# A change to a kernel

A Trainium2 kernel in raw Bass. Each change is traced through the code before it is run; then its result is given, and at the end why.

## The inputs

The reference program's inputs, by name, type and shape:

~~~text
x: float32 [3125, 128]
src: int32 [103125]
dst: int32 [103125]
edge_type_8: int32 [103125]
edge_weight: float32 [103125]
L0_gnn_V: float32 [4, 128, 128]
L0_gnn_w_comp: float32 [8, 4]
L0_gnn_loop_w: float32 [128, 128]
L0_gnn_bias: float32 [128]
L0_gnn_ffn_w: float32 [128, 128]
L0_gnn_ffn_b: float32 [128]
L0_gnn_ln_g: float32 [128]
L0_gnn_ln_b: float32 [128]
L1_gnn_Wq1: float32 [128, 128]
L1_gnn_bq1: float32 [128]
L1_gnn_Wk1: float32 [128, 128]
L1_gnn_bk1: float32 [128]
L1_gnn_Wv1: float32 [128, 128]
L1_gnn_bv1: float32 [128]
L1_gnn_Ws1: float32 [128, 128]
L1_gnn_bs1: float32 [128]
L1_gnn_Wq2: float32 [128, 128]
L1_gnn_bq2: float32 [128]
L1_gnn_Wk2: float32 [128, 128]
L1_gnn_bk2: float32 [128]
L1_gnn_Wv2: float32 [128, 128]
L1_gnn_bv2: float32 [128]
L1_gnn_Ws2: float32 [128, 128]
L1_gnn_bs2: float32 [128]
~~~

## The kernel

This version passes the check below. Parts that the changes do not touch are left out, as marked.

~~~python
from contextlib import ExitStack
import concourse.bass as bass
from concourse import mybir
F32 = mybir.dt.float32
BF16 = mybir.dt.bfloat16
I32 = mybir.dt.int32
U32 = mybir.dt.uint32
ALU = mybir.AluOpType
ACT = mybir.ActivationFunctionType
AX = mybir.AxisListType
NODES, EDGES, D = 3125, 103125, 128
RELS, BASES = 8, 4
HEADS, HD = 2, 64
T = 25
# ... lines 15 to 21 stand in the diff
CW = 500
CH = 7
# ... lines 24 to 27 left out
def widths():
    return [min(CW, NODES - CW * j) for j in range(CH)]
class Steps:
    def __init__(self, eng, sem, done=0):
        self.eng, self.sem, self.done = eng, sem, done
    def __call__(self, ins):
        ins.then_inc(self.sem, 1)
        self.done = self.done + 1
        self.eng.wait_ge(self.sem, self.done)
# ... lines 37 to 44 left out
def wait(eng, sem, value):
    if not is_int(value) or value > 0:
        eng.wait_ge(sem, value)
def build(nc, a, out):
    ctx = ExitStack()
    with ctx:
# ... lines 51 to 53 left out
        m = {
# ... lines 55 to 58 left out
            "x1": dram("x1", (NODES, D), F32),
            "bias": dram("bias", (T, 128, NODES), F32),
        }
        kept = ExitStack()
        with kept:
            def sb(name, shape, dt):
                return kept.enter_context(nc.sbuf_tensor(name, shape, dt))
            m["eye"] = sb("eye", [128, 128], F32)
# ... lines 67 to 72 stand in the diff
                m["x"] = sb1("x_rows", [R, T, D], F32)
                m["h"] = sb1("h_rows", [R, T, D], F32)
# ... lines 75 to 87 left out
def prepare(nc, a, m):
    ctx = ExitStack()
    with ctx:
        def sb(name, shape, dt):
            return ctx.enter_context(nc.sbuf_tensor(name, shape, dt))
        def sem(name):
            return ctx.enter_context(nc.semaphore(name))
        x, xT, eye, ones, ps = m["x"], m["xT"], m["eye"], m["ones"], m["ps"]
# ... lines 96 to 102 stand in the diff
        ti = sb("type_int", [R, EC], I32)
        wf = sb("weight", [R, EC], F32)
        sf = sb("src_f", [R, EC], F32)
        df = sb("dst_f", [R, EC + SLOTS], F32)
        tf = sb("type_f", [R, EC], F32)
        cf = sb("chunk_f", [R, EC], F32)
        rec = sb("rec", [R, EC, 3], F32)
        srcs = sb("srcs", [R, EC, 2], F32)
        junk = sb("junk", [R, EC], F32)
        count = sb("count", [R, T + 4], F32)
        sizes = sb("sizes", [1, T], F32)
        large = sb("large", [1, 1], F32)
# ... lines 115 to 151 stand in the diff
        def _(pool):
            nc.gpsimd.iota(m["iota"][:, :], pattern=[[1, 128]], base=0, channel_multiplier=0,
                           allow_small_or_imprecise_dtypes=True).then_inc(const, 1)
            nc.gpsimd.memset(ones[:, :], 1.0).then_inc(const, 1)
# ... lines 156 to 161 stand in the diff
            pe.wait_ge(const, 3)
            for n, (g, k) in enumerate(groups):
                if n >= 2:
                    pe.wait_ge(xt_ok, n - 1)
# ... lines 166 to 183 stand in the diff
                act.wait_ge(xt_ps, n + 1)
                nc.scalar.copy(xT[:, g * R:(g + k) * R], ps[n % 2][:, 0:k * R]).then_inc(xt_ok, 1)
            for t in range(T):
# ... lines 187 to 193 stand in the diff
            V_ = nc.vector
            V_.memset(pad_rec[:, :, :], 0.0)
            V_.memset(count[:, :], 0.0)
# ... lines 197 to 212 stand in the diff
            for b in range(1, BASES):
                for r in range(RELS):
                    last = V_.scalar_tensor_tensor(W[:, r, :], V[:, b, :], comp[:, BASES * r + b:BASES * r + b + 1],
                                                   W[:, r, :], ALU.mult, ALU.add)
# ... lines 217 to 222 stand in the diff
            V_.scalar_tensor_tensor(rec[:, :, 0], tf[:, :], float(NODES), sf[:, :], ALU.mult, ALU.add)
            V_.tensor_copy(rec[:, :, 1], df[:, 0:EC])
            V_.tensor_copy(rec[:, :, 2], wf[:, :]).then_inc(rec_ok, 1)
            then(V_.tensor_scalar(cf[:, :], sf[:, :], 1.0 / R, -0.496, ALU.mult, ALU.add))
            then(V_.tensor_scalar_add(cf[:, :], cf[:, :], MAGIC))
            then(V_.tensor_scalar_add(cf[:, :], cf[:, :], -MAGIC))
            V_.tensor_copy(srcs[:, :, 1], cf[:, :])
            V_.scalar_tensor_tensor(srcs[:, :, 0], cf[:, :], -float(R), sf[:, :], ALU.mult, ALU.add).then_inc(src_ok, 1)
            v.wait_ge(cnt_ps, 1)
            V_.tensor_copy(m["starts"][:, :], ps[2][:, 0:T + 2])
            then(V_.tensor_copy(bad[:, :], ps[2][0:1, T + 2:T + 4]))
            then(V_.tensor_tensor(sizes[:, :], m["starts"][0:1, 1:T + 1], m["starts"][0:1, 0:T], ALU.subtract))
            then(V_.tensor_scalar(sizes[:, :], sizes[:, :], float(PAD), None, ALU.is_gt))
            then(V_.tensor_reduce(large[:, :], sizes[:, :], AX.X, ALU.add))
# ... lines 237 to 247 stand in the diff
        def sb(name, shape, dt):
            return ctx.enter_context(nc.sbuf_tensor(name, shape, dt))
        def sem(name):
            return ctx.enter_context(nc.semaphore(name))
        h, xT, eye, ones, iota, starts, ps = (m[k] for k in ("h", "xT", "eye", "ones", "iota", "starts", "ps"))
        G = sb("gathered", [128, 2, COLS, D + 1], F32)
        A = sb("dst_onehot", [128, 2, COLS, R], F32)
        win = [sb(f"window{i}", [128, COLS * 3], F32) for i in range(2)]
        widx = [sb(f"window_at{i}", [128, 1], U32) for i in range(2)]
        rel = [sb(f"rel_at{i}", [128, COLS], U32) for i in range(2)]
        ell = [sb(f"slots{i}", [64, 2, SLOTS * 2], F32) for i in range(2)]
# ... lines 259 to 261 left out
        dab = [sb(f"degree_ab{i}", [64, 2], F32) for i in range(2)]
        start = sb("tile_start", [64, 1], F32)
# ... lines 264 to 271 stand in the diff
        iob = sb("iota_b", [128, 128], BF16)
        L = sb("low_onehot", [128, PAIRS, R], BF16)
        H = sb("high_onehot", [128, PAIRS, 2 * T], BF16)
        CT = sb("countsT", [R, T, 2 * PAIRS], F32)
        bias = [sb(f"bias{i}", [128, NODES], F32) for i in range(2)]
        lns = [sb(f"ln{i}", [R, CW], F32) for i in range(2)]
# ... lines 278 to 284 stand in the diff
        ell_in = [sem("ell_in0"), sem("ell_in1")]
        out_ok = [sem("bias_out0"), sem("bias_out1")]
        xt_ok, agg, deg_ok, st_ok, eidx_ok = sem("xt_ok_m"), sem("agg"), sem("deg_ok"), sem("st_ok"), sem("eidx_ok")
        codes_ok, codes_ps, lh_ok = sem("codes_ok"), sem("codes_ps"), sem("lh_ok")
        c_ps, c_ok, t_ps, ln_ok, masked, bias_ok = (sem("c_ps"), sem("c_ok"), sem("t_ps"), sem("ln_ok"), sem("masked"),
                                                    sem("bias_ok"))
        WINDOW_AFTER, SLOTS_AFTER = COLS // 2, COLS - 6
# ... lines 292 to 295 left out
        def _(pool):
            nc.gpsimd.iota(lane[:, :], pattern=[[0, 1]], base=0, channel_multiplier=COLS,
                           allow_small_or_imprecise_dtypes=True).then_inc(gps, 1)
            nc.gpsimd.memset(tri[:, :, :], 1.0).then_inc(gps, 1)
            pool.wait_ge(gps, 2)
            for q in range(2):
                nc.gpsimd.affine_select(out=tri[:, q, :], in_=tri[:, q, :], compare_op=ALU.is_gt, fill=0.0,
                                        base=PAIRS * q, pattern=[[1, 64]], channel_multiplier=-1)
                nc.gpsimd.affine_select(out=tri[:, 2 + q, :], in_=tri[:, 2 + q, :], compare_op=ALU.is_equal, fill=0.0,
                                        base=PAIRS * q, pattern=[[1, 64]], channel_multiplier=-1).then_inc(gps, 1)
            pool.wait_ge(gps, 4)
            nc.gpsimd.memset(tri[:, 2, PAIRS:64], 0.0).then_inc(const, 1)
            settled = Steps(pool, gps, 4)
            def settle():
                pool.wait_ge(gps, settled.done)
# ... lines 311 to 328 left out
            def step(t, par):
                settled.done = 4 + (1 + 2 * min(t, T) + max(0, t - 1) if is_int(t) else t * 3)
                if inside(t):
# ... lines 332 to 335 left out
                    for j in range(COLS):
                        nc.gpsimd.indirect_dma_start(out=G[:, par, j, 0:D], out_offset=None, in_=m["rel_table"],
                                                     in_offset=bass.IndirectOffsetOnAxis(ap=rel[par][:, j:j + 1], axis=0)).then_inc(g_in[par], 16)
# ... lines 339 to 344 left out
            pool.wait_ge(const, 2)
            window(0, 0)
            pipeline_loop(pool, step)
# ... lines 348 to 355 stand in the diff
                if inside(v):
                    sp.wait_ge(bias_ok, (v + 1) * CH)
# ... lines 358 to 362 left out
        def _(v_):
# ... lines 364 to 372 left out
            V.engine_nop().then_inc(const, 1)
            V.tensor_copy(nodes[:, :], iota[:, 0:R]).then_inc(dve, 1)
            v_.wait_ge(dve, 1)
            v_.wait_ge(const, 2)
            def window_at(t, par):
                V.tensor_tensor(widx[par][:, :], starts[:, bass.ds(t, 1)], lane[:, :], ALU.add).then_inc(at_ok, 1)
# ... lines 379 to 425 left out
            def bias_rows(v, par, then):
                if not is_int(v) or v >= 2:
                    v_.wait_ge(out_ok[par], half(v, par) * 16)
                for j in range(CH):
                    n = v * CH + j
                    row = bias[par][0:R, CW * j:CW * j + cw[j]]
                    v_.wait_ge(ln_ok, n + 1)
                    V.tensor_scalar(row, psT[(par + j) % 2][0:R, 0:cw[j]], 0.0, NEG, ALU.is_equal, ALU.mult).then_inc(masked, 1)
                    v_.wait_ge(masked, n + 1)
                    V.tensor_tensor(row, row, lns[(par + j) % 2][:, 0:cw[j]], ALU.add).then_inc(bias_ok, 1)
# ... lines 436 to 449 left out
            window_at(1, 1)
            rows_at(0, 0)
# ... lines 452 to 458 stand in the diff
                if inside(v):
                    pe.wait_ge(codes_ok, v + 1)
# ... lines 461 to 464 left out
                if inside(u):
                    pe.wait_ge(xt_ok, u + 1)
# ... lines 467 to 502 left out
        def _(act):
            def step(t, par):
# ... lines 505 to 513 left out
                if inside(v):
                    if not is_int(v) or v >= 1:
                        act.wait_ge(t_ps, v * CH)
                    for j in range(CH):
                        act.wait_ge(c_ps, v * CH + j + 1)
                        k = pairs[j]
                        for q in range(2):
                            src = psC[(par + j) % 2][0:R, 0:2 * T * k].rearrange("p (i q c) -> p i q c", i=k, q=2)[:, :, q, :]
# ... lines 522 to 524 left out
                    for j in range(CH):
                        n = v * CH + j
                        act.wait_ge(t_ps, n + 1)
                        if not is_int(v) or n >= 2:
                            act.wait_ge(bias_ok, n - 1)
                        nc.scalar.activation(lns[(par + j) % 2][:, 0:cw[j]], psT[(par + j) % 2][0:R, 0:cw[j]], ACT.Ln,
                                             bias=tiny[0:R, :]).then_inc(ln_ok, 1)
            act.wait_ge(const, 2)
            pipeline_loop(act, step)
def message_any(nc, a, m):
    ctx = ExitStack()
    with ctx:
        def sb(name, shape, dt):
            return ctx.enter_context(nc.sbuf_tensor(f"{name}_any", shape, dt))
        def sem(name):
            return ctx.enter_context(nc.semaphore(f"{name}_any"))
        h, xT, ones, iota, ps = (m[k] for k in ("h", "xT", "ones", "iota", "ps"))
        edges = sb("edges", [128, BLOCKS, 3], F32)
        lohi = sb("lohi", [128, BLOCKS, 2], F32)
        srcs = sb("srcs", [128, BLOCKS, 1], F32)
# ... lines 545 to 549 left out
        B = sb("src_onehot", [128, NODES], BF16)
        every = sb("all_nodes", [128, NODES], F32)
# ... lines 552 to 564 stand in the diff
        CHAIN = 4 * BLOCKS + 3
        block = ctx.enter_context(nc.Block())
# ... lines 567 to 576 stand in the diff
            sp.wait_ge(z["stored"], 16 * (BLOCKS + 1))
            with sp.Fori(0, T) as t:
                with sp.Fori(0, BLOCKS) as b:
                    sp.wait_ge(z["summed"], t * SUMS + b + 1)
                    sp.dma_start(G[:, :], m["messages"][bass.ds(b, 1), :, :].rearrange("a p f -> (a p) f")).then_inc(z["m_in"], 16)
                sp.wait_ge(z["dve"], 1 + (t + 1) * CHAIN)
                sp.dma_start(m["bias"][bass.ds(t, 1), :, :].rearrange("a p n -> (a p) n"), rows[:, :]).then_inc(z["bias_out"], 16)
            sp.wait_ge(z["bias_out"], 16 * (T + 1))
        @block.gpsimd
        def _(pool):
            nc.gpsimd.iota(every[:, :], pattern=[[1, NODES]], base=0, channel_multiplier=0,
                           allow_small_or_imprecise_dtypes=True).then_inc(z["iota_ok"], 1)
            nc.gpsimd.memset(spare[:, :], 0.0).then_inc(z["settled"], 1)
            with pool.Fori(0, BLOCKS) as b:
                pool.wait_ge(z["at_ok"], b + 1)
                pool.wait_ge(z["settled"], b + 1)
                nc.gpsimd.tensor_tensor(spare[:, :], spare[:, :], spare[:, :], ALU.add).then_inc(z["settled"], 1)
                nc.gpsimd.indirect_dma_start(out=G[:, :], out_offset=None, in_=m["rel_table"],
                                             in_offset=bass.IndirectOffsetOnAxis(ap=at[:, :], axis=0)).then_inc(z["g_in"], 16)
        @block.scalar
        def _(act):
            with act.Fori(0, T) as t:
                act.wait_ge(z["dve"], 1 + t * CHAIN)
                nc.scalar.copy(xt[:, :], xT[:, bass.ds(t * R, R)]).then_inc(z["xt_ok"], 1)
                act.wait_ge(z["summed"], (t + 1) * SUMS)
                for j in range(CH):
                    last = nc.scalar.activation(lns[:, CW * j:CW * j + cw[j]], ps[j][0:R, 0:cw[j]], ACT.Ln, bias=tiny[0:R, :])
# ... lines 604 to 610 stand in the diff
                nc.tensor.matmul(ps[CH][0:R, 0:D], xt[:, :], loopw[:, :], start=True, stop=False)
                nc.tensor.matmul(ps[CH][0:R, 0:D], ones[0:1, 0:R], lbias[:, :], start=False, stop=False)
                for j in range(CH):
                    last = nc.tensor.matmul(ps[j][0:R, 0:cw[j]], zero[:, 0:R], zero[:, 0:cw[j]], start=True, stop=False)
                last.then_inc(z["summed"], 1)
                with pe.Fori(0, BLOCKS) as b:
# ... lines 617 to 620 left out
                    last.then_inc(z["summed"], 1)
# ... lines 622 to 624 left out
                last.then_inc(z["summed"], 1)
        @block.vector
        def _(v):
            V = nc.vector
            V.memset(tiny[:, :], 1.0e-37)
# ... lines 630 to 636 stand in the diff
            V.engine_nop().then_inc(z["bias_out"], 16)
            V.engine_nop().then_inc(z["stored"], 16)
            with v.Fori(0, BLOCKS) as b:
                v.wait_ge(z["stored"], (b + 1) * 16)
                V.tensor_copy(at[:, :], edges[:, bass.ds(b, 1), 0:1].rearrange("p a c -> p (a c)")).then_inc(z["at_ok"], 1)
            with v.Fori(0, T) as t:
                with v.Fori(0, BLOCKS) as b:
                    then = Steps(v, z["dve"], 1 + t * CHAIN + b * 4)
                    v.wait_ge(z["summed"], t * SUMS + b + 1)
# ... lines 646 to 650 left out
                    v.wait_ge(z["m_in"], (t * BLOCKS + b + 1) * 16)
                    then(V.tensor_scalar(G[:, :], G[:, :], cur[:, 2:3], None, ALU.mult))
                then = Steps(v, z["dve"], 1 + t * CHAIN + 4 * BLOCKS)
                v.wait_ge(z["summed"], (t + 1) * SUMS)
                v.wait_ge(z["ln_ok"], t + 1)
                v.wait_ge(z["bias_out"], 16 * (t + 1))
# ... lines 657 to 670 left out
def first_norms(nc, a, m):
    ctx = ExitStack()
    with ctx:
        def sb(name, shape, dt):
            return ctx.enter_context(nc.sbuf_tensor(name, shape, dt))
# ... lines 676 to 704 stand in the diff
            sp.wait_ge(kept, 16 * len(groups))
        @block.gpsimd
        def _(pool):
            nc.gpsimd.memset(half_power[:, :, :], -0.5).then_inc(rooted, 1)
            for n in range(2 * len(groups)):
                k = groups[n // 2][1]
                pool.wait_ge(asked, n + 1)
                pool.wait_ge(rooted, 1)
                nc.gpsimd.tensor_tensor(rstd[:, 0:k, :], rstd[:, 0:k, :], half_power[:, 0:k, :], ALU.pow).then_inc(rooted, 1)
        @block.tensor
        def _(pe):
            def turn_h(n):
                g, k = groups[n]
                if n >= 2:
                    pe.wait_ge(h_ok, n - 1)
                for i in range(k):
                    last = nc.tensor.transpose(ps[n % 2][:, i * R:(i + 1) * R], h[:, g + i, :], eye[0:R, 0:R])
                last.then_inc(h_ps, 1)
            def turn_x(n):
                g, k = groups[n]
                pe.wait_ge(x_ok, n + 1)
                if n >= 2:
                    pe.wait_ge(t_ok, n - 1)
                for i in range(k):
# ... lines 729 to 735 stand in the diff
                if n + 1 < len(groups):
                    turn_h(n + 1)
                pe.wait_ge(h_ok, n + 1)
                if n >= 2:
                    pe.wait_ge(y_ok, n - 1)
                for i in range(k):
                    to = ps[2 + n % 2][0:R, i * D:(i + 1) * D]
                    nc.tensor.matmul(to, ones[0:1, 0:R], ffnb[:, :], start=True, stop=False)
                    last = nc.tensor.matmul(to, hT[n % 2][:, i * R:(i + 1) * R], ffnT[:, :], start=False, stop=True)
                last.then_inc(y_ps, 1)
# ... lines 746 to 749 left out
        def _(act):
            def turn(n):
                g, k = groups[n]
                act.wait_ge(t_ps, n + 1)
                nc.scalar.copy(xT[:, g * R:(g + k) * R], ps[4 + n % 2][:, 0:k * R]).then_inc(t_ok, 1)
            act.wait_ge(f_ps, 1)
            nc.scalar.copy(ffnT[:, :], ps[6][:, 0:D]).then_inc(f_ok, 1)
            for n, (g, k) in enumerate(groups):
                act.wait_ge(h_ps, n + 1)
                if n >= 2:
                    act.wait_ge(y_ps, n - 1)
                nc.scalar.copy(hT[n % 2][:, 0:k * R], ps[n % 2][:, 0:k * R]).then_inc(h_ok, 1)
# ... lines 762 to 764 left out
                turn(n)
        @block.vector
# ... lines 767 to 773 stand in the diff
                v.wait_ge(y_ps, n + 1)
                V.tensor_tensor(b, ps[2 + n % 2][0:R, 0:k * D].rearrange("p (t f) -> p t f", f=D), xs, ALU.add).then_inc(y_ok, 1)
                v.wait_ge(y_ok, n + 1)
                then(norm_rows(V, then, b, b, stats, mean, rstd, k, 1.0e-8, asked, lambda: v.wait_ge(rooted, 2 * n + 2)))
                then(V.tensor_tensor(b, b, gain[:, :].unsqueeze(1).to_broadcast([R, k, D]), ALU.mult))
                then(V.tensor_tensor(b, b, shift[:, :].unsqueeze(1).to_broadcast([R, k, D]), ALU.add))
                then(V.tensor_tensor(b, b, xs, ALU.add))
                norm_rows(V, then, xs, b, stats, mean, rstd, k, 1.0e-5, asked,
                          lambda: v.wait_ge(rooted, 2 * n + 3)).then_inc(x_ok, 1)
                v.wait_ge(x_ok, n + 1)
def norm_rows(V, then, to, rows, stats, mean, rstd, k, eps, asked, root, spare=None):
    for i in range(k):
        last = V.bn_stats(stats[:, i, :], rows[:, i, :])
    then(last)
    if spare is not None:
        V.memset(spare, 0.0).then_inc(then.sem, 1)
        then.done = then.done + 1
    for i in range(k):
        last = V.bn_aggr(mean[:, i, :], stats[:, i, :])
    then(last)
    V.tensor_scalar_add(rstd[:, 0:k, :], mean[:, 0:k, 1:2], eps).then_inc(asked, 1)
    root()
    for i in range(k):
        last = V.tensor_scalar(to[:, i, :], rows[:, i, :], mean[:, i, 0:1], rstd[:, i, :], ALU.subtract, ALU.mult)
    return last
def conv(nc, a, m, layer, out):
    ctx = ExitStack()
    with ctx:
        def sb(name, shape, dt):
            return ctx.enter_context(nc.sbuf_tensor(f"{name}_l{layer}", shape, dt))
        def sem(name):
# ... lines 805 to 814 stand in the diff
        q_now = sb("q_tile", [128, R], F32)
        spare3 = sb("spare3", [R, 1], F32)
        qhi, qsmall, qrest = sb("q_hi", [128, 1, R], BF16), sb("q_mid_lo", [128, 2, R], BF16), sb("q_rest", [128, R], F32)
        krest = [sb(f"k_rest{i}", [128, CW], F32) for i in range(2)]
        vals = sb("values", [R, T, HEADS, HD + 1], F32)
        x_now = [sb(f"in_tile{i}", [128, R], F32) for i in range(2)]
        bias = [sb(f"bias_rows{i}", [128, NODES], F32) for i in range(2)]
# ... lines 822 to 824 left out
        top = sb("top", [R, HEADS], F32)
        neg = [sb(f"neg_max{i}", [R, HEADS], F32) for i in range(2)]
        den = sb("sum", [R, HEADS, 1], F32)
        rows = [sb(f"rows{i}", [R, 1, D], F32) for i in range(2)]
        x_old = [sb(f"x_rows{i}", [R, 1, D], F32) for i in range(2)]
        skip = sb("skip", [R, D], F32)
        OT = [sb(f"sumsT{i}", [HD + 1, HEADS, R], F32) for i in range(2)]
# ... lines 832 to 838 stand in the diff
        z = {n: sem(n) for n in names}
        b_in = [sem("b_in0"), sem("b_in1")]
        x_in = [sem("x_rows_in0"), sem("x_rows_in1")]
        out_ok = [sem("rows_out0"), sem("rows_out1")]
        groups = [(g, min(4, T - g)) for g in range(0, T, 4)]
        cw = widths()
        psS, psT, psO = ps[0:4], ps[4:6], ps[6:8]
# ... lines 846 to 852 stand in the diff
        EXP_AT = 3
        on_v = [sum(c < i for c in ON_V) for i in range(NT + 1)]
        block = ctx.enter_context(nc.Block())
        def chunk_out(eng, u, i):
            if i in ON_V:
                wait(eng, z["pt"], u * len(ON_V) + (on_v[i] + 1))
            else:
# ... lines 860 to 873 stand in the diff
                        sp.wait_ge(z["masked"], (t - 1) * NT)
                    sp.dma_start(bias[par][:, :], m["bias"][bass.ds(t, 1), :, :].rearrange("a p n -> (a p) n")).then_inc(b_in[par], 16)
                if layer == 2 and inside(t):
                    if not is_int(t) or t >= 2:
                        sp.wait_ge(z["asked"], t - 1)
                    sp.dma_start(x_old[par][:, 0, :], m["x1"][bass.ds(t * R, R), :]).then_inc(x_in[par], 16)
                if layer == 2 and inside(t - 2):
                    sp.wait_ge(z["rows_ok"], t - 1)
                    sp.dma_start(out[bass.ds((t - 2) * R, R), :], rows[par][:, 0, :]).then_inc(out_ok[par], 16)
# ... lines 883 to 887 left out
        def _(pool):
            nc.gpsimd.memset(half_power[:, :, :], -0.5)
            nc.gpsimd.memset(vals[:, :, :, HD:HD + 1], 1.0).then_inc(z["one"], 1)
            pool.wait_ge(z["one"], 1)
            pool.wait_ge(z["q_ok"], CH)
# ... lines 893 to 905 left out
            def step(t, par):
# ... lines 907 to 912 left out
                if layer == 2 and inside(t - 2):
                    pool.wait_ge(z["asked"], t - 1)
                    nc.gpsimd.tensor_tensor(rstd[:, :, :], rstd[:, :, :], half_power[:, :, :], ALU.pow).then_inc(z["rooted"], 1)
# ... lines 916 to 922 stand in the diff
                    pe.wait_ge(z["krest_ok"], 2 * j - 2)
                nc.tensor.matmul(ps[j % 2][:, 0:cw[j]], W["q"][:, :], inT[:, CW * j:CW * j + cw[j]], start=True, stop=True).then_inc(z["q_ps"], 1)
                for hd in range(HEADS):
                    nc.tensor.matmul(ps[(2, 3, 6, 7)[(2 * j + hd) % 4]][:, 0:cw[j]], Wk[:, hd, :, :].rearrange("f i c -> f (i c)"),
                                     inT[:, CW * j:CW * j + cw[j]], start=True, stop=True).then_inc(z["kk_ps"], 1)
            for n, (g, k) in enumerate(groups):
                if n >= 2:
                    pe.wait_ge(z["v_ok"], n - 1)
                for i in range(k):
                    to = ps[4 + n % 2][0:R, i * D:(i + 1) * D]
                    nc.tensor.matmul(to, ones[0:1, 0:R], bv[:, :], start=True, stop=False)
                    last = nc.tensor.matmul(to, inT[:, (g + i) * R:(g + i + 1) * R], W["v"][:, :], start=False, stop=True)
                last.then_inc(z["v_ps"], 1)
            pe.wait_ge(z["q_ok"], CH)
            pe.wait_ge(z["k_ok"], KU)
            pe.wait_ge(z["v_ok"], len(groups))
            pe.wait_ge(z["one"], 1)
            def product(u, up, i):
                hd, c = i // CH, i % CH
                chunk_out(pe, u, i)
                to = psO[up][0:HD + 1, R * hd:R * (hd + 1)]
# ... lines 944 to 956 left out
            def step(t, par):
                u, up, w = t - 1, 1 - par, t - 2
                for j in range(CH):
                    for hd_s in range(HEADS):
# ... lines 961 to 966 left out
                        for i in TURN[j][hd_s]:
                            hd, c = i // CH, i % CH
                            if c in (0, EXP_AT):
                                pe.wait_ge(z["exp_ok"], u * 4 + (2 * hd + 1 + (c > 0)))
# ... lines 971 to 978 left out
                            last.then_inc(z["t_ps"], 1)
# ... lines 980 to 983 left out
                    if j == 2 and inside(w):
                        pe.wait_ge(z["ot_ok"], w + 1)
                        pe.wait_ge(z["x_cur"], w + 1)
                        for hd in range(HEADS):
                            nc.tensor.transpose(psO[par][0:R, 256 + 128 * hd:256 + 128 * hd + HD + 1], OT[par][:, hd, :],
                                                       eye[0:HD + 1, 0:HD + 1])
                        to = psO[par][0:R, 0:D]
                        nc.tensor.matmul(to, ones[0:1, 0:R], bs[:, :], start=True, stop=False)
                        nc.tensor.matmul(to, x_now[par][:, :], W["s"][:, :], start=False, stop=True).then_inc(z["o_ps"], 1)
                    if layer == 1 and j == 5 and inside(w):
                        pe.wait_ge(z["rows_ok"], w + 1)
                        nc.tensor.transpose(psO[par][:, 128:128 + R], rows[par][:, 0, :], eye[0:R, 0:R]).then_inc(z["r_ps"], 1)
# ... lines 996 to 1002 stand in the diff
                nc.scalar.copy(kparts[:, hd, 1, CW * j:CW * j + cw[j]], krest[n % 2][:, 0:cw[j]]).then_inc(z["kmid_ok"], 1)
            for n in range(KU):
                j, hd = n // 2, n % 2
                act.wait_ge(z["kk_ps"], n + 1)
                nc.scalar.activation(kparts[:, hd, 0, CW * j:CW * j + cw[j]], ps[(2, 3, 6, 7)[n % 4]][:, 0:cw[j]], ACT.Identity,
                                     bias=bk[:, hd:hd + 1]).then_inc(z["khi_ok"], 1)
# ... lines 1009 to 1011 left out
            def lay_q(t, par):
                act.wait_ge(z["pool"], (t + 1) * Q_STEPS)
                if not is_int(t) or t >= 2:
                    act.wait_ge(z["qk"], (t - 1) * NT)
# ... lines 1016 to 1020 left out
            def sums_out(w, par):
# ... lines 1022 to 1024 left out
                nc.scalar.copy(OT[par][:, :, :], psO[par][0:HD + 1, 0:2 * R].rearrange("p (h n) -> p h n", h=HEADS)).then_inc(z["ot_ok"], 1)
            def step(t, par):
# ... lines 1027 to 1037 left out
                if inside(u):
                    for i in range(NT):
# ... lines 1040 to 1044 left out
                        act.wait_ge(z["t_ps"], u * NT + (i + 1))
                        if i >= 4 or not is_int(u) or u >= 1:
                            act.wait_ge(z["pv_ok"], u * NT + (i - 3))
                        nc.scalar.copy(PT[(2 * up + i) % 4][:, 0:cw[c]], psT[i % 2][0:R, 0:cw[c]]).then_inc(z["pa_ok"], 1)
# ... lines 1049 to 1057 left out
            def turned(w, par):
                act.wait_ge(z["r_ps"], w + 1)
                nc.scalar.copy(m["hT"][:, bass.ds(w * R, R)], psO[par][:, 128:128 + R]).then_inc(z["r_ok"], 1)
            lay_q(0, 0)
            pipeline_loop(act, step)
        @block.vector
# ... lines 1064 to 1070 stand in the diff
                at = slice(CW * j, CW * j + cw[j])
                V.tensor_copy(kparts[other, hd, 2, at], kparts[other, hd, 0, at])
                v.wait_ge(z["kmid_ok"], n + 1)
                V.tensor_tensor(kparts[own, hd, 2, at], krest[n % 2][own, 0:cw[j]], kparts[own, hd, 1, at], ALU.subtract).then_inc(z["k_ok"], 1)
            for n in range(KU):
                j, hd = n // 2, n % 2
                v.wait_ge(z["khi_ok"], n + 1)
                if n >= 2:
                    v.wait_ge(z["k_ok"], n - 1)
                V.scalar_tensor_tensor(krest[n % 2][:, 0:cw[j]], ps[(2, 3, 6, 7)[n % 4]][:, 0:cw[j]], bk[:, hd:hd + 1],
                                       kparts[:, hd, 0, CW * j:CW * j + cw[j]], ALU.add, ALU.subtract).then_inc(z["krest_ok"], 1)
# ... lines 1082 to 1085 left out
                v.wait_ge(z["q_ps"], j + 1)
                V.tensor_scalar(qT[:, CW * j:CW * j + cw[j]], ps[j % 2][:, 0:cw[j]], bq[:, :], float(HD) ** -0.5, ALU.add, ALU.mult).then_inc(z["q_ok"], 1)
            k_low(KU - 1)
            for n, (g, k) in enumerate(groups):
                v.wait_ge(z["v_ps"], n + 1)
                V.tensor_copy(vals[:, g:g + k, :, 0:HD], ps[4 + n % 2][0:R, 0:k * D].rearrange("p (t h f) -> p t h f", h=HEADS, f=HD)).then_inc(z["v_ok"], 1)
# ... lines 1092 to 1149 left out
                    V.tensor_scalar_mul(neg[par][:, :], top[:, :], -1.0).then_inc(z["neg_ok"], 1)
# ... lines 1151 to 1167 left out
~~~

## The check

Each version is built for the chip and then run in the instruction-level simulator with its race detector on. The run must end, and the outputs must be finite and agree with the reference within bounds. A version can fail by a data race, a semaphore race, a deadlock, NaN or inf, wrong values, a read of memory that it has not written, or a refusal by the build. The simulator fills memory that was never written with NaN and refuses most reads of bytes that still belong to an earlier tile.

## Change 1, to the kernel above

~~~diff
--- before.py
+++ after.py
@@ -15,7 +15,7 @@
 R = NODES // T
 EC = EDGES // R
 SLOTS = 64
-COLS = 35
+COLS = 34
 PAD = COLS * 128
 BLOCKS = -(-EDGES // 128)
 PAIRS = 63
@@ -67,6 +67,15 @@
             m["ones"] = sb("ones", [128, 128], F32)
             m["xT"] = sb("xT", [128, NODES], F32)
             m["ps"] = [kept.enter_context(nc.psum_tensor(f"ps{i}", [128, 512], F32)) for i in range(8)]
+            m["loop_w"], m["loop_bias"] = sb("loop_w", [128, D + 1], F32), sb("loop_bias", [1, D + 1], F32)
+            m["ffn"], m["ffn_b"] = sb("ffn", [D, D], F32), sb("ffn_b", [1, D], F32)
+            m["ln_g"], m["ln_b"] = sb("ln_g", [R, D], F32), sb("ln_b", [R, D], F32)
+            for layer in (1, 2):
+                for c in "qvs":
+                    m[f"W{c}{layer}"] = sb(f"W{c}{layer}", [D, D], F32)
+                m[f"Wk{layer}"] = sb(f"Wk{layer}", [D, HEADS, 2, HD], F32)
+                m[f"bq{layer}"], m[f"bk{layer}"] = sb(f"bq{layer}", [D, 1], F32), sb(f"bk{layer}", [D, HEADS], F32)
+                m[f"bv{layer}"], m[f"bs{layer}"] = sb(f"bv{layer}", [1, D], F32), sb(f"bs{layer}", [1, D], F32)
             with ExitStack() as first:
                 def sb1(name, shape, dt):
                     return first.enter_context(nc.sbuf_tensor(name, shape, dt))
@@ -96,7 +105,7 @@
         V = sb("V", [128, BASES, D], F32)
         comp = sb("comp", [128, RELS * BASES], F32)
         W = sb("W", [128, RELS, D], F32)
-        rows = sb("rel_rows", [R, 2, RELS, D], F32)
+        rows = sb("rel_rows", [128, 2, RELS, D], F32)
         si = sb("src_int", [R, EC], I32)
         di = sb("dst_int", [R, EC], I32)
         dn = sb("dst_next", [R, SLOTS], I32)
@@ -115,37 +124,50 @@
         bad = sb("bad", [1, 2], F32)
         pad_rec = sb("pad_rec", [128, COLS, 3], F32)
         pad_src = sb("pad_src", [128, COLS, 2], F32)
-        x_in, w_in, e_in, n_in = sem("x_in"), sem("w_in"), sem("e_in"), sem("n_in")
+        x_in, v_in, w_in, e_in, n_in = sem("x_in"), sem("v_in"), sem("w_in"), sem("e_in"), sem("n_in")
         const, dve, sent = sem("const"), sem("dve_p"), sem("sent")
         xt_ps, xt_ok, w_ok = sem("xt_ps"), sem("xt_ok"), sem("w_ok")
-        rel_ps, rel_a, rel_v = sem("rel_ps"), sem("rel_a"), sem("rel_v")
+        rel_ps, rel_a = sem("rel_ps"), sem("rel_a")
         rel_out = [sem("rel_out0"), sem("rel_out1")]
         rec_ok, src_ok, pad_ok, cnt_ok, cnt_ps = sem("rec_ok"), sem("src_ok"), sem("pad_ok"), sem("cnt_ok"), sem("cnt_ps")
         block = ctx.enter_context(nc.Block())
         groups = [(g, min(4, T - g)) for g in range(0, T, 4)]
+        def load_constants(sp):
+            def load(to, src):
+                sp.dma_start(to, src).then_inc(w_in, 16)
+            load(m["loop_w"][:, 0:D], a["L0_gnn_loop_w"])
+            load(m["loop_bias"][:, 0:D], a["L0_gnn_bias"].rearrange("(a n) -> a n", a=1))
+            load(m["ffn"][:, :], a["L0_gnn_ffn_w"])
+            load(m["ffn_b"][:, :], a["L0_gnn_ffn_b"].rearrange("(a n) -> a n", a=1))
+            load(m["ln_g"][:, :], a["L0_gnn_ln_g"].partition_broadcast(R))
+            load(m["ln_b"][:, :], a["L0_gnn_ln_b"].partition_broadcast(R))
+            for layer in (1, 2):
+                for c in "qvs":
+                    load(m[f"W{c}{layer}"][:, :], a[f"L1_gnn_W{c}{layer}"])
+                for i in range(2):
+                    load(m[f"Wk{layer}"][:, :, i, :], a[f"L1_gnn_Wk{layer}"].rearrange("f (h c) -> f h c", h=HEADS))
+                    load(m[f"bk{layer}"][HD * i:HD * (i + 1), :], a[f"L1_gnn_bk{layer}"].rearrange("(h c) -> c h", h=HEADS))
+                load(m[f"bq{layer}"][:, :], a[f"L1_gnn_bq{layer}"].rearrange("(n a) -> n a", a=1))
+                for c in "vs":
+                    load(m[f"b{c}{layer}"][:, :], a[f"L1_gnn_b{c}{layer}"].rearrange("(a n) -> a n", a=1))
+        W_IN = 16 * (6 + 2 * 10)
         @block.sync
         def _(sp):
             sp.dma_start(x[:, :, :], a["x"].rearrange("(t p) f -> p t f", p=R)).then_inc(x_in, 16)
+            sp.dma_start(V[:, :, :], a["L0_gnn_V"].rearrange("b i o -> i b o")).then_inc(v_in, 16)
+            sp.dma_start(comp[:, :], a["L0_gnn_w_comp"].rearrange("r b -> (r b)").partition_broadcast(128)).then_inc(v_in, 16)
             sp.dma_start(di[:, :], a["dst"].rearrange("(p n) -> p n", n=EC)).then_inc(e_in, 16)
             sp.dma_start(dn[0:R - 1, :], a["dst"].rearrange("(p n) -> p n", n=EC)[1:R, 0:SLOTS]).then_inc(e_in, 16)
-            sp.dma_start(V[:, :, :], a["L0_gnn_V"].rearrange("b i o -> i b o")).then_inc(w_in, 16)
-            sp.dma_start(comp[:, :], a["L0_gnn_w_comp"].rearrange("r b -> (r b)").partition_broadcast(128)).then_inc(w_in, 16)
             sp.dma_start(si[:, :], a["src"].rearrange("(p n) -> p n", n=EC)).then_inc(n_in, 16)
             sp.dma_start(ti[:, :], a["edge_type_8"].rearrange("(p n) -> p n", n=EC)).then_inc(n_in, 16)
             sp.dma_start(wf[:, :], a["edge_weight"].rearrange("(p n) -> p n", n=EC)).then_inc(n_in, 16)
-            sp.wait_ge(pad_ok, 1)
-            sp.dma_start(m["records"][EDGES:EDGES + PAD, :].rearrange("(p n) c -> p n c", p=128), pad_rec[:, :, :]).then_inc(sent, 16)
-            sp.dma_start(m["sources"][EDGES:EDGES + PAD, :].rearrange("(p n) c -> p n c", p=128), pad_src[:, :, :]).then_inc(sent, 16)
-            sp.wait_ge(rec_ok, 1)
-            sp.dma_start(m["records"][0:EDGES, :].rearrange("(p n) c -> p n c", n=EC), rec[:, :, :]).then_inc(sent, 16)
-            sp.wait_ge(src_ok, 1)
-            sp.dma_start(m["sources"][0:EDGES, :].rearrange("(p n) c -> p n c", n=EC), srcs[:, :, :]).then_inc(sent, 16)
-            table = m["rel_table"].rearrange("(r t p) f -> p t r f", t=T, p=R)
+            load_constants(sp)
+            table = m["rel_table"].rearrange("(r n) f -> n r f", r=RELS)
             for t in range(T):
+                n = min(128, NODES - 128 * t)
                 sp.wait_ge(rel_a, t + 1)
-                sp.wait_ge(rel_v, t + 1)
-                sp.dma_start(table[:, t], rows[:, t % 2]).then_inc(rel_out[t % 2], 16)
-            sp.wait_ge(sent, 64)
+                sp.dma_start(table[128 * t:128 * t + n], rows[0:n, t % 2]).then_inc(rel_out[t % 2], 16)
+            sp.wait_ge(w_in, W_IN)
             sp.wait_ge(rel_out[0], 16 * ((T + 1) // 2))
             sp.wait_ge(rel_out[1], 16 * (T // 2))
         @block.gpsimd
@@ -156,6 +178,14 @@
             pool.wait_ge(const, 2)
             nc.gpsimd.affine_select(out=eye[:, :], in_=ones[:, :], compare_op=ALU.is_equal, fill=0.0, base=0,
                                     pattern=[[-1, 128]], channel_multiplier=1).then_inc(const, 1)
+            pool.wait_ge(pad_ok, 1)
+            pool.dma_start(m["records"][EDGES:EDGES + PAD, :].rearrange("(p n) c -> p n c", p=128), pad_rec[:, :, :]).then_inc(sent, 16)
+            pool.dma_start(m["sources"][EDGES:EDGES + PAD, :].rearrange("(p n) c -> p n c", p=128), pad_src[:, :, :]).then_inc(sent, 16)
+            pool.wait_ge(rec_ok, 1)
+            pool.dma_start(m["records"][0:EDGES, :].rearrange("(p n) c -> p n c", n=EC), rec[:, :, :]).then_inc(sent, 16)
+            pool.wait_ge(src_ok, 1)
+            pool.dma_start(m["sources"][0:EDGES, :].rearrange("(p n) c -> p n c", n=EC), srcs[:, :, :]).then_inc(sent, 16)
+            pool.wait_ge(sent, 64)
         @block.tensor
         def _(pe):
             pe.wait_ge(x_in, 16)
@@ -166,18 +196,18 @@
                 for i in range(k):
                     last = nc.tensor.transpose(ps[n % 2][0:128, i * R:(i + 1) * R], x[:, g + i, :], eye[0:R, 0:R])
                 last.then_inc(xt_ps, 1)
-            pe.wait_ge(cnt_ok, 1)
-            nc.tensor.matmul(ps[2][:, 0:T + 4], ones[0:R, 0:128], count[:, :], start=True, stop=True).then_inc(cnt_ps, 1)
             pe.wait_ge(w_ok, 1)
             pe.wait_ge(xt_ok, len(groups))
             for t in range(T):
+                n = min(128, NODES - 128 * t)
                 if t >= 2:
                     pe.wait_ge(rel_a, t - 1)
-                    pe.wait_ge(rel_v, t - 1)
                 for h in range(2):
-                    last = nc.tensor.matmul(ps[4 + 2 * (t % 2) + h][0:R, :], xT[:, t * R:(t + 1) * R],
+                    last = nc.tensor.matmul(ps[4 + 2 * (t % 2) + h][0:n, :], xT[:, 128 * t:128 * t + n],
                                             W[:, 4 * h:4 * h + 4, :], start=True, stop=True)
                 last.then_inc(rel_ps, 1)
+            pe.wait_ge(cnt_ok, 1)
+            nc.tensor.matmul(ps[2][:, 0:T + 4], ones[0:R, 0:128], count[:, :], start=True, stop=True).then_inc(cnt_ps, 1)
         @block.scalar
         def _(act):
             for n, (g, k) in enumerate(groups):
@@ -187,7 +217,11 @@
                 act.wait_ge(rel_ps, t + 1)
                 if t >= 2:
                     act.wait_ge(rel_out[t % 2], 16 * (t // 2))
-                nc.scalar.copy(rows[:, t % 2, 0:4, :], ps[4 + 2 * (t % 2)][0:R, :].rearrange("p (r f) -> p r f", f=D)).then_inc(rel_a, 1)
+                n = min(128, NODES - 128 * t)
+                for h in range(2):
+                    last = nc.scalar.copy(rows[0:n, t % 2, 4 * h:4 * h + 4, :],
+                                          ps[4 + 2 * (t % 2) + h][0:n, :].rearrange("p (r f) -> p r f", f=D))
+                last.then_inc(rel_a, 1)
         @block.vector
         def _(v):
             then = Steps(v, dve)
@@ -197,16 +231,7 @@
             V_.memset(df[:, EC:EC + SLOTS], 1.0e6)
             then(V_.memset(pad_src[:, :, :], -512.0))
             V_.memset(pad_rec[:, :, 1:2], -1000.0).then_inc(pad_ok, 1)
-            v.wait_ge(e_in, 32)
-            V_.tensor_copy(df[:, 0:EC], di[:, :])
-            then(V_.tensor_copy(df[0:R - 1, EC:EC + SLOTS], dn[0:R - 1, :]))
-            for t in range(1, T + 1):
-                then(V_.tensor_scalar(junk[:, :], df[:, 0:EC], float(R * t), None, ALU.is_lt, ALU.add, accum_out=count[:, t:t + 1]))
-            then(V_.tensor_tensor(junk[:, :], df[:, 0:EC], df[:, 1:EC + 1], ALU.is_gt))
-            then(V_.tensor_reduce(count[:, T + 2:T + 3], junk[:, :], AX.X, ALU.add))
-            then(V_.tensor_tensor(junk[:, :], df[:, 0:EC], df[:, SLOTS:EC + SLOTS], ALU.is_equal))
-            V_.tensor_reduce(count[:, T + 3:T + 4], junk[:, :], AX.X, ALU.add).then_inc(cnt_ok, 1)
-            v.wait_ge(w_in, 32)
+            v.wait_ge(v_in, 32)
             for r in range(RELS):
                 V_.tensor_scalar(W[:, r, :], V[:, 0, :], comp[:, BASES * r:BASES * r + 1], None, ALU.mult)
             then(V_.memset(bad[:, :], 0.0))
@@ -217,6 +242,15 @@
                     if r == RELS - 1 and b < BASES - 1:
                         then(last)
             last.then_inc(w_ok, 1)
+            v.wait_ge(e_in, 32)
+            V_.tensor_copy(df[:, 0:EC], di[:, :])
+            then(V_.tensor_copy(df[0:R - 1, EC:EC + SLOTS], dn[0:R - 1, :]))
+            for t in range(1, T + 1):
+                then(V_.tensor_scalar(junk[:, :], df[:, 0:EC], float(R * t), None, ALU.is_lt, ALU.add, accum_out=count[:, t:t + 1]))
+            then(V_.tensor_tensor(junk[:, :], df[:, 0:EC], df[:, 1:EC + 1], ALU.is_gt))
+            then(V_.tensor_reduce(count[:, T + 2:T + 3], junk[:, :], AX.X, ALU.add))
+            then(V_.tensor_tensor(junk[:, :], df[:, 0:EC], df[:, SLOTS:EC + SLOTS], ALU.is_equal))
+            V_.tensor_reduce(count[:, T + 3:T + 4], junk[:, :], AX.X, ALU.add).then_inc(cnt_ok, 1)
             v.wait_ge(n_in, 48)
             V_.tensor_copy(sf[:, :], si[:, :])
             then(V_.tensor_copy(tf[:, :], ti[:, :]))
@@ -237,11 +271,6 @@
             then(V_.tensor_tensor(bad[:, 0:1], bad[:, 0:1], bad[:, 1:2], ALU.add))
             then(V_.tensor_tensor(bad[:, 0:1], bad[:, 0:1], large[:, :], ALU.add))
             then(V_.tensor_scalar(m["flag"][:, :], bad[:, 0:1], 0.0, None, ALU.is_gt))
-            for t in range(T):
-                v.wait_ge(rel_ps, t + 1)
-                if t >= 2:
-                    v.wait_ge(rel_out[t % 2], 16 * (t // 2))
-                V_.tensor_copy(rows[:, t % 2, 4:8, :], ps[5 + 2 * (t % 2)][0:R, :].rearrange("p (r f) -> p r f", f=D)).then_inc(rel_v, 1)
 def message(nc, a, m):
     ctx = ExitStack()
     with ctx:
@@ -264,8 +293,7 @@
         lane = sb("lane", [128, 1], F32)
         nodes = sb("tile_nodes", [128, R], F32)
         tri = sb("tri", [128, 4, 64], F32)
-        loopw = sb("loop_w", [128, D + 1], F32)
-        lbias = sb("loop_bias", [1, D + 1], F32)
+        loopw, lbias = m["loop_w"], m["loop_bias"]
         off = sb("unused", [64, 2, SLOTS], F32)
         codes = sb("codes", [128, 2, 2, SLOTS], F32)
         codesT = sb("codesT", [128, 2, 64], BF16)
@@ -278,7 +306,7 @@
         tiny = sb("tiny", [128, 1], F32)
         spare = sb("spare", [128, 1], F32)
         psA, psS, psC, psT, psK = ps[0:2], ps[2], ps[3:5], ps[5:7], ps[7]
-        const, w_in, dve, gps = sem("m_const"), sem("m_w_in"), sem("dve_m"), sem("pool_m")
+        const, dve, gps = sem("m_const"), sem("dve_m"), sem("pool_m")
         at_ok, rel_ok, hot_ok, scaled = sem("at_ok"), sem("rel_ok"), sem("hot_ok"), sem("scaled")
         win_in = [sem("win_in0"), sem("win_in1")]
         g_in = [sem("g_in0"), sem("g_in1")]
@@ -348,8 +376,6 @@
             pool.wait_ge(win_in[T % 2], 16 * ((T + 1) // 2))
         @block.sync
         def _(sp):
-            sp.dma_start(loopw[:, 0:D], a["L0_gnn_loop_w"]).then_inc(w_in, 16)
-            sp.dma_start(lbias[:, 0:D], a["L0_gnn_bias"].rearrange("(a n) -> a n", a=1)).then_inc(w_in, 16)
             sp.wait_ge(const, 2)
             def step(t, par):
                 v = t - 2
@@ -452,7 +478,6 @@
             pipeline_loop(v_, step)
         @block.tensor
         def _(pe):
-            pe.wait_ge(w_in, 32)
             pe.wait_ge(const, 2)
             def step(t, par):
                 v, u = t - 2, t - 1
@@ -552,13 +577,12 @@
         nodes = sb("tile_nodes", [128, R], F32)
         xt = sb("xT_tile", [128, R], F32)
         zero = sb("zero", [1, CW], F32)
-        loopw = sb("loop_w", [128, D], F32)
-        lbias = sb("loop_bias", [1, D], F32)
+        loopw, lbias = m["loop_w"][:, 0:D], m["loop_bias"][:, 0:D]
         lns = sb("ln", [R, NODES], F32)
         rows = sb("bias_rows", [128, NODES], F32)
         tiny = sb("tiny", [128, 1], F32)
         spare = sb("spare", [128, 1], F32)
-        names = ("w_in", "iota_ok", "dve", "at_ok", "settled", "g_in", "stored", "m_in", "summed", "xt_ok", "ln_ok", "bias_out")
+        names = ("e_in", "iota_ok", "dve", "at_ok", "settled", "g_in", "stored", "m_in", "summed", "xt_ok", "ln_ok", "bias_out")
         z = {n: sem(n) for n in names}
         cw = widths()
         SUMS = BLOCKS + 2
@@ -567,10 +591,8 @@
         @block.sync
         def _(sp):
             n = 128 * BLOCKS
-            sp.dma_start(edges[:, :, :], m["records"][0:n, :].rearrange("(p n) c -> p n c", p=128)).then_inc(z["w_in"], 16)
-            sp.dma_start(lohi[:, :, :], m["sources"][0:n, :].rearrange("(p n) c -> p n c", p=128)).then_inc(z["w_in"], 16)
-            sp.dma_start(loopw[:, :], a["L0_gnn_loop_w"]).then_inc(z["w_in"], 16)
-            sp.dma_start(lbias[:, :], a["L0_gnn_bias"].rearrange("(a n) -> a n", a=1)).then_inc(z["w_in"], 16)
+            sp.dma_start(edges[:, :, :], m["records"][0:n, :].rearrange("(p n) c -> p n c", p=128)).then_inc(z["e_in"], 16)
+            sp.dma_start(lohi[:, :, :], m["sources"][0:n, :].rearrange("(p n) c -> p n c", p=128)).then_inc(z["e_in"], 16)
             with sp.Fori(0, BLOCKS) as b:
                 sp.wait_ge(z["g_in"], (b + 1) * 16)
                 sp.dma_start(m["messages"][bass.ds(b, 1), :, :].rearrange("a p f -> (a p) f"), G[:, :]).then_inc(z["stored"], 16)
@@ -604,7 +626,7 @@
                 last.then_inc(z["ln_ok"], 1)
         @block.tensor
         def _(pe):
-            pe.wait_ge(z["w_in"], 64)
+            pe.wait_ge(z["e_in"], 32)
             with pe.Fori(0, T) as t:
                 pe.wait_ge(z["dve"], 1 + t * CHAIN)
                 pe.wait_ge(z["xt_ok"], t + 1)
@@ -630,7 +652,7 @@
             V.memset(zero[:, :], 0.0)
             V.memset(rows[96:128, :], 0.0)
             V.tensor_copy(nodes[:, :], iota[:, 0:R])
-            v.wait_ge(z["w_in"], 64)
+            v.wait_ge(z["e_in"], 32)
             v.wait_ge(z["iota_ok"], 1)
             V.scalar_tensor_tensor(srcs[:, :, 0], lohi[:, :, 1], float(R), lohi[:, :, 0], ALU.mult, ALU.add).then_inc(z["dve"], 1)
             v.wait_ge(z["dve"], 1)
@@ -676,29 +698,22 @@
         def sem(name):
             return ctx.enter_context(nc.semaphore(name))
         x, xT, h, eye, ones, ps = m["x"], m["xT"], m["h"], m["eye"], m["ones"], m["ps"]
-        ffn = sb("ffn", [D, D], F32)
+        ffn, ffnb, gain, shift = m["ffn"], m["ffn_b"], m["ln_g"], m["ln_b"]
         ffnT = sb("ffnT", [D, D], F32)
-        ffnb = sb("ffn_b", [1, D], F32)
-        gain = sb("ln_g", [R, D], F32)
-        shift = sb("ln_b", [R, D], F32)
         hT = [sb(f"hT{i}", [D, 4 * R], F32) for i in range(2)]
         y = [sb(f"y{i}", [R, 4, D], F32) for i in range(2)]
         stats = sb("stats", [R, 4, 6], F32)
         mean = sb("mean", [R, 4, 2], F32)
         rstd = sb("rstd", [R, 4, 1], F32)
         half_power = sb("minus_half", [R, 4, 1], F32)
-        w_in, dve, f_ps, f_ok, h_ps, h_ok, y_ps, y_ok, x_ok, t_ps, t_ok, asked, rooted = (
-            sem("f_" + n) for n in ("w_in", "dve", "ffn_ps", "ffn_ok", "h_ps", "h_ok", "y_ps", "y_ok", "x_ok", "t_ps", "t_ok",
+        dve, f_ps, f_ok, h_ps, h_ok, y_ps, y_ok, x_ok, t_ps, t_ok, asked, rooted = (
+            sem("f_" + n) for n in ("dve", "ffn_ps", "ffn_ok", "h_ps", "h_ok", "y_ps", "y_ok", "x_ok", "t_ps", "t_ok",
                                     "asked", "rooted"))
         kept = sem("f_kept")
         groups = [(g, min(4, T - g)) for g in range(0, T, 4)]
         block = ctx.enter_context(nc.Block())
         @block.sync
         def _(sp):
-            sp.dma_start(ffn[:, :], a["L0_gnn_ffn_w"]).then_inc(w_in, 16)
-            sp.dma_start(ffnb[:, :], a["L0_gnn_ffn_b"].rearrange("(a n) -> a n", a=1)).then_inc(w_in, 16)
-            sp.dma_start(gain[:, :], a["L0_gnn_ln_g"].partition_broadcast(R)).then_inc(w_in, 16)
-            sp.dma_start(shift[:, :], a["L0_gnn_ln_b"].partition_broadcast(R)).then_inc(w_in, 16)
             for n, (g, k) in enumerate(groups):
                 sp.wait_ge(x_ok, n + 1)
                 sp.dma_start(m["x1"].rearrange("(t p) f -> p t f", p=R)[:, g:g + k, :], x[:, g:g + k, :]).then_inc(kept, 16)
@@ -729,7 +744,6 @@
                     last = nc.tensor.transpose(ps[4 + n % 2][:, i * R:(i + 1) * R], x[:, g + i, :], eye[0:R, 0:R])
                 last.then_inc(t_ps, 1)
             turn_h(0)
-            pe.wait_ge(w_in, 64)
             nc.tensor.transpose(ps[6][:, 0:D], ffn[:, :], eye[:, :]).then_inc(f_ps, 1)
             pe.wait_ge(f_ok, 1)
             for n, (g, k) in enumerate(groups):
@@ -767,7 +781,6 @@
         def _(v):
             then = Steps(v, dve)
             V = nc.vector
-            v.wait_ge(w_in, 64)
             for n, (g, k) in enumerate(groups):
                 b = y[n % 2][:, 0:k, :]
                 xs = x[:, g:g + k, :]
@@ -805,10 +818,9 @@
             return ctx.enter_context(nc.semaphore(f"{name}_l{layer}"))
         eye, ones, ps = m["eye"], m["ones"], m["ps"]
         inT = m["xT"] if layer == 1 else m["hT"]
-        W = {c: sb("W" + c, [D, D], F32) for c in "qvs"}
-        Wk = sb("Wk", [D, HEADS, 2, HD], F32)
-        bq, bk = sb("bq", [D, 1], F32), sb("bk", [D, HEADS], F32)
-        bv, bs = sb("bv", [1, D], F32), sb("bs", [1, D], F32)
+        W = {c: m[f"W{c}{layer}"] for c in "qvs"}
+        Wk = m[f"Wk{layer}"]
+        bq, bk, bv, bs = (m[f"b{c}{layer}"] for c in "qkvs")
         qT = sb("qT", [128, NODES + R], F32)
         kparts = sb("k_parts", [128, HEADS, 3, NODES], BF16)
         qparts = [sb(f"q_parts{i}", [128, HEADS, 2, R], BF16) for i in range(2)]
@@ -832,7 +844,7 @@
         stats, mean, rstd = sb("stats", [R, 1, 6], F32), sb("mean", [R, 1, 2], F32), sb("rstd", [R, 1, 1], F32)
         half_power = sb("minus_half", [R, 1, 1], F32)
         spare, spare2 = sb("spare", [R, 1], F32), sb("spare2", [R, 1], F32)
-        names = ("w_in", "dve", "q_ps", "q_ok", "k_ok", "v_ps", "v_ok", "qk", "masked", "neg_ok", "exp_ok", "t_ps", "pa_ok",
+        names = ("dve", "q_ps", "q_ok", "k_ok", "v_ps", "v_ok", "qk", "masked", "neg_ok", "exp_ok", "t_ps", "pa_ok",
                  "pv_ok", "pt", "skip_ok", "rows_ok", "r_ps", "r_ok", "one", "fin_ok", "dve2", "asked",
                  "rooted", "carried", "ot_ok", "o_ps", "x_cur", "q_laid", "kk_ps", "khi_ok",
                  "krest_ok", "kmid_ok", "pool")
@@ -846,7 +858,6 @@
         ON_V = (1, 4, 7, 10, 13)
         NT = HEADS * CH
         TURN = [((), ()), ((0,), (1,)), ((2,), (3,)), ((4,), (5,)), ((6,), (7, 8)), ((9,), (10, 11)), ((12,), (13,))]
-        W_IN = 16 * 10
         KU = CH * HEADS
         Q_STEPS = 6
         EXP_BEFORE = {3: 2, 6: 3}
@@ -860,14 +871,6 @@
                 wait(eng, z["pa_ok"], u * (NT - len(ON_V)) + (i - on_v[i] + 1))
         @block.sync
         def _(sp):
-            for c in "qvs":
-                sp.dma_start(W[c][:, :], a[f"L1_gnn_W{c}{layer}"]).then_inc(z["w_in"], 16)
-            for i in range(2):
-                sp.dma_start(Wk[:, :, i, :], a[f"L1_gnn_Wk{layer}"].rearrange("f (h c) -> f h c", h=HEADS)).then_inc(z["w_in"], 16)
-                sp.dma_start(bk[HD * i:HD * (i + 1), :], a[f"L1_gnn_bk{layer}"].rearrange("(h c) -> c h", h=HEADS)).then_inc(z["w_in"], 16)
-            sp.dma_start(bq[:, :], a[f"L1_gnn_bq{layer}"].rearrange("(n a) -> n a", a=1)).then_inc(z["w_in"], 16)
-            for b, c in ((bv, "v"), (bs, "s")):
-                sp.dma_start(b[:, :], a[f"L1_gnn_b{c}{layer}"].rearrange("(a n) -> a n", a=1)).then_inc(z["w_in"], 16)
             def step(t, par):
                 if inside(t):
                     if not is_int(t) or t >= 2:
@@ -916,7 +919,6 @@
             pipeline_loop(pool, step)
         @block.tensor
         def _(pe):
-            pe.wait_ge(z["w_in"], W_IN)
             for j in range(CH):
                 if j >= 2:
                     pe.wait_ge(z["q_ok"], j - 1)
@@ -996,7 +998,6 @@
             pipeline_loop(pe, step)
         @block.scalar
         def _(act):
-            act.wait_ge(z["w_in"], W_IN)
             def k_mid(n):
                 j, hd = n // 2, n % 2
                 act.wait_ge(z["krest_ok"], n + 1)
@@ -1064,7 +1065,6 @@
         def _(v):
             V = nc.vector
             V.memset(qT[:, NODES:NODES + R], 0.0)
-            v.wait_ge(z["w_in"], W_IN)
             def k_low(n):
                 j, hd = n // 2, n % 2
                 own, other = slice(HD * hd, HD * (hd + 1)), slice(HD * (1 - hd), HD * (2 - hd))
~~~

### Trace

1. Hunks in order.
 - `COLS` 35 to 34: `PAD` 4480 to 4352, and every shape and loop built on `COLS`.
 - `build`: constants allocated in `kept` as `m[...]`.
 - `prepare`: `rows` grows from R to 128 partitions; `v_in` added, `rel_v` gone; `load_constants` on SP with `w_in`; record and source stores move to Pool.
 - Table stores become 128-node tiles; PE moves the count matmul after the table loop; ACT copies both halves; DVE forms W first and loses its table copies.
 - `message`, `message_any`, `first_norms`, `conv`: own loads, buffers and `w_in` waits removed; names point into `m`.

2. `COLS`. G is [128, 2, 34, 129] and A [128, 2, 34, 125], both smaller. `WINDOW_AFTER` is 17 as before (35//2 = 17), `SLOTS_AFTER` 28, both below 34. `lane` steps by `channel_multiplier=COLS`, so a window covers 34*128 = 4352 rows. A start of at most 103125 plus 4352 ends at 107477 = EDGES+PAD, exactly where `pad_rec` ends. Can a tile be too big? The test `float(PAD), None, ALU.is_gt` moves with the window, and a larger tile sets the flag. The mean tile is 103125/25 = 4125. `message_any` reads 806*128 = 103168 records, under 107477. Lines that split the columns in `message` are left out; nothing printed holds a bare 35.

3. SP loads. `load_constants` issues 6 loads, then per layer 3 + 4 + 1 + 2 = 10: 26 in all, and `W_IN = 16 * (6 + 2 * 10)` = 416. The sole wait on `w_in` is `sp.wait_ge(w_in, W_IN)`, the full total, so no partial count can be met by another DMA's engines; the Trainium skill warns that intermediate values say nothing about which data landed. `v_in` gets 2 DMAs and is waited at 32; `e_in` 2 and 32; `n_in` 3 and 48. All full totals.

4. Names. Is each new name filled before its first read?
 - `loop_w`, `loop_bias`, `ffn`, `ffn_b`, `ln_g`, `ln_b` each have a load; `Wq/Wv/Ws`, both halves of `Wk`, both halves of `bk` (0:64, 64:128), `bq`, `bv`, `bs` for layers 1 and 2 have one too.
 - The consumers are in later Blocks, and SP does not leave prepare's Block before `w_in` reaches 416. The old code hands `xT`, `eye` and `starts` across the same boundary without a semaphore, so the boundary carries the order here as well.
 - Column D of `loop_w` is not loaded. The old buffer was also D+1 wide and also loaded on 0:D only; the alias in `message` keeps the names `loopw, lbias`, so any fill under those names hits the new bytes. That fill lies in unprinted lines.
 - `message_any` takes `[:, 0:D]`, which is wholly loaded; it reads `loopw[:, :]` as [128,128] and `lbias[:, :]` as [1,128].
 - In `conv` the generator over "qkvs" unpacks in the order bq, bk, bv, bs, matching the left side.

5. Table loop on PE. t=0: n = 128, `xT[:, 0:128]`, outputs `ps[4]`, `ps[5]`. t=1: `ps[6]`, `ps[7]`. t=2: waits `rel_a` 1, back to banks 4 and 5. t=24: n = min(128, 3125-3072) = 53, `xT[:, 3072:3125]`, banks 4 and 5 after `rel_a` 23. Rows 0..3124 are each made once. All of xT is present because of `pe.wait_ge(xt_ok, len(groups))`. Each output is 512 fp32, one bank, which fits the PSUM rule.

6. ACT. Does one increment cover two copies? `last.then_inc(rel_a, 1)` sits on the h=1 copy; the Trainium skill gives the ScalarE queue as strict FIFO, and the increment fires with completion of the later one. PE then rewrites both banks after `rel_a`. ACT reads tile t from one pair while PE writes the other pair; with DVE's copies gone, banks 4 to 7 have one reader. Reads span `0:n`, exactly what PE wrote, so the last tile touches no stale partition.

7. `rows` slots. t=2 waits `rel_out[0]` 16, t=3 `rel_out[1]` 16, t=24 `rel_out[0]` 192 = the 12 earlier even stores. A store of t is issued after `rel_a` t+1, so one store per semaphore is in flight. The end waits are 16*13 and 16*12; 13 even and 12 odd tiles agree. `table` is n r f; `table[128t:128t+n]` is [n, 8, 128], and `rows[0:n, t%2]` is [n, 8, 128]. Row r*3125+n matches `tf * NODES + sf`. Partition is dim 0.

8. Is there a cycle? DVE: `pad_ok`, then `v_in`, W, `w_ok`, then `e_in`, counts, `cnt_ok`, `n_in`, `rec_ok`, `src_ok`, then waits `cnt_ps`. PE: transposes, `w_ok`, 25 tiles needing `rel_a`, then `cnt_ok`, `cnt_ps`. ACT needs `rel_ps` and `rel_out`. SP needs only `rel_a` after its unblocked loads. Pool needs `pad_ok`, `rec_ok`, `src_ok`. The table loop never waits on the counts, so PE reaches the count matmul; SP no longer waits for `rec_ok`. It runs to the end.

9. DVE hazards after the move. `V` and `comp` land before `v.wait_ge(v_in, 32)`. W's eight first forms are followed by `then(V_.memset(bad...))`, whose wait precedes the multiply-adds; each round ends in `then(last)` until the one with `w_ok`. `df`'s tail memset precedes `then(V_.memset(pad_src...))`, so the later copy of `dn` is ordered after it. `count` is zeroed before that same wait. `ps[2]` is written by the count matmul and read after `cnt_ps`, with no other use.

10. Pool stores. `pad_rec`'s full memset comes before the wait on `pad_src`, and its column-1 memset increments `pad_ok`; both pads are therefore settled. `rec` and `srcs` follow `rec_ok` and `src_ok`. Four stores give 64, waited at `pool.wait_ge(sent, 64)` at the end, so DRAM is whole before `message`. No cast occurs, F32 to F32 going by `rec` and `srcs`; the DRAM dtype lines are left out but unchanged.

11. Removed waits. In `message`, PE still waits `const` 2. In `message_any`, `e_in` has 2 DMAs and both readers wait 32; `CHAIN` is untouched. In `first_norms`, the ffn transpose uses `ps[6]` with data already resident, and `gain`, `shift` likewise. In `conv`, ACT's `bk` reads come after `kk_ps`; `qT`'s tail memset shares no bytes with later `q_ok` writes. None of the removed waits ordered anything besides those loads.

12. Space. Added kept bytes: 516+516+4*512 = 3080, and per layer 1536+1024+4+8+1024 = 3596, so 10272. `conv` drops 3596 and `first_norms` 2048 net against it. `message` drops 1032 for the two loop buffers and about 2 KiB from G and A, growing about 7 KiB. Its printed buffers (G 35088, A 34000, L 15750, H 6300, CT 12600, bias 25000, lns 4000 and smaller ones) with x, h, xT come near 180 KiB or less, below the 208 KiB of the SBUF page. Left-out buffers keep the total from being closed.

13. Weighing. No order, count or shape disagreed. The riskiest new access is the later phases' unguarded read of the kept constants, closed by `sp.wait_ge(w_in, W_IN)` with 26 loads. Residual doubt lies in space and in unprinted column splits for 34. The forecast is that the version passes.

Verdict before the run: it passes the check (chance of passing: 85 in 100).

### Result

The version passed the check.

## Why change 1 passed

A near version failed with a semaphore race:

~~~text
SemaphoreRace: DVE (I-387) waits for semaphore $101 w_in >= 32, which can be met by SP (I-53) (incremented it to 16), SP (I-54) (incremented it to 32) and also by SP (I-69) (incremented it to 192), SP (I-70) (incremented it to 208): on hardware the wait may pass after either.
~~~

From that version to this one:

~~~diff
--- before.py
+++ after.py
@@ -16,5 +16,5 @@
 EC = EDGES // R
 SLOTS = 64
-COLS = 35
+COLS = 34
 PAD = COLS * 128
 BLOCKS = -(-EDGES // 128)
@@ -125,5 +125,5 @@
         pad_rec = sb("pad_rec", [128, COLS, 3], F32)
         pad_src = sb("pad_src", [128, COLS, 2], F32)
-        x_in, w_in, e_in, n_in = sem("x_in"), sem("w_in"), sem("e_in"), sem("n_in")
+        x_in, v_in, w_in, e_in, n_in = sem("x_in"), sem("v_in"), sem("w_in"), sem("e_in"), sem("n_in")
         const, dve, sent = sem("const"), sem("dve_p"), sem("sent")
         xt_ps, xt_ok, w_ok = sem("xt_ps"), sem("xt_ok"), sem("w_ok")
@@ -151,10 +151,10 @@
                 for c in "vs":
                     load(m[f"b{c}{layer}"][:, :], a[f"L1_gnn_b{c}{layer}"].rearrange("(a n) -> a n", a=1))
-        W_IN = 16 * (2 + 6 + 2 * 10)
+        W_IN = 16 * (6 + 2 * 10)
         @block.sync
         def _(sp):
             sp.dma_start(x[:, :, :], a["x"].rearrange("(t p) f -> p t f", p=R)).then_inc(x_in, 16)
-            sp.dma_start(V[:, :, :], a["L0_gnn_V"].rearrange("b i o -> i b o")).then_inc(w_in, 16)
-            sp.dma_start(comp[:, :], a["L0_gnn_w_comp"].rearrange("r b -> (r b)").partition_broadcast(128)).then_inc(w_in, 16)
+            sp.dma_start(V[:, :, :], a["L0_gnn_V"].rearrange("b i o -> i b o")).then_inc(v_in, 16)
+            sp.dma_start(comp[:, :], a["L0_gnn_w_comp"].rearrange("r b -> (r b)").partition_broadcast(128)).then_inc(v_in, 16)
             sp.dma_start(di[:, :], a["dst"].rearrange("(p n) -> p n", n=EC)).then_inc(e_in, 16)
             sp.dma_start(dn[0:R - 1, :], a["dst"].rearrange("(p n) -> p n", n=EC)[1:R, 0:SLOTS]).then_inc(e_in, 16)
@@ -232,5 +232,5 @@
             then(V_.memset(pad_src[:, :, :], -512.0))
             V_.memset(pad_rec[:, :, 1:2], -1000.0).then_inc(pad_ok, 1)
-            v.wait_ge(w_in, 32)
+            v.wait_ge(v_in, 32)
             for r in range(RELS):
                 V_.tensor_scalar(W[:, r, :], V[:, 0, :], comp[:, BASES * r:BASES * r + 1], None, ALU.mult)
~~~

The easiest place to break was the vector engine's wait for the basis weights. This change puts 26 constant loads on `w_in`, which SP issues without waiting for any of them. The two loads of `V` and `comp` go on their own semaphore instead: `v_in` gets 2 × 16 = 32 and `v.wait_ge(v_in, 32)` asks for all of it. `w_in` gets 416 and has one printed wait, `sp.wait_ge(w_in, W_IN)`, also the full total.

The near version counted `V` and `comp` on `w_in` as well, 28 loads and 448 in all, with `v.wait_ge(w_in, 32)`. The message names that wait: I-53 and I-54, likely `V` and `comp`, can meet it, and so can I-69 and I-70, which are among the constant loads.

The deciding rule stands in the Trainium skill's DMA page: a DMA's increment arrives as separate engine completions, so with several DMAs in flight an intermediate count does not tell which data landed. By that page a chip could form `W` from bytes of `V` that have not arrived (not run).

The trace in hindsight. The forecast was right. Step 3 decided it, setting each load group's total against its wait.

Step 12's "come near 180 KiB or less" holds for what it lists: `message`'s own printed buffers with `x`, `h` and `xT` come to 177,586 bytes, about 173.4 KiB. It leaves out `eye`, `ones` and the 10,272 bytes of kept constants, which are also held during `message`; with them the printed buffers come to at least 188,882 bytes, about 184.5 KiB. The 208 KiB limit still lies above that.

Step 12's total and step 2's column splits rested on left-out lines. The passing build settles the space doubt, and the run settles the use of 34 columns for this input in the simulator. Step 4's order across the Block boundary was inferred from the earlier code; the race detector reported nothing there.

To carry over. When DMA loads are added to or moved onto a semaphore, check that every wait on it counts all the DMAs on it except those ordered after the wait or after the increments that it counts; loads needed earlier, with no such order, take their own semaphore.
